# A change to a kernel

A Trainium2 kernel in raw Bass. Each change is traced through the code before it is run; then its result is given, and at the end why.

## The inputs

From the reference program:

~~~python
kernel_name = 'mk_vit_tower_d2_tok_img768_r4_fd49d6'
~~~

The reference program's inputs, by name, type and shape:

~~~text
x: float32 [8, 3, 64, 64]
L0_tok_W0: float32 [64, 48]
L0_tok_b0: float32 [64]
L0_tok_W1: float32 [64, 192]
L0_tok_b1: float32 [64]
L0_tok_W2: float32 [64, 768]
L0_tok_b2: float32 [64]
L0_tok_Wf: float32 [192, 192]
L0_tok_bf: float32 [192]
L0_tok_idx0: int32 [4096]
L0_tok_idx1: int32 [1024]
L0_tok_idx2: int32 [256]
L0_attn_w_in: float32 [576, 192]
L0_attn_w_out: float32 [192, 192]
L0_ffn_router_w: float32 [8, 192]
L0_ffn_w1: float32 [8, 192, 768]
L0_ffn_w2: float32 [8, 768, 192]
L1_attn_W_attn: float32 [192, 576]
L1_attn_b_attn: float32 [576]
L1_attn_P_q: float32 [192, 96]
L1_attn_P_k: float32 [192, 96]
L1_attn_P_v: float32 [192, 96]
L1_attn_W_back: float32 [96, 192]
L1_attn_W_proj: float32 [192, 192]
L1_attn_b_proj: float32 [192]
L1_ffn_Wr: float32 [8, 192]
L1_ffn_W1: float32 [8, 768, 192]
L1_ffn_b1: float32 [8, 768]
L1_ffn_W2: float32 [8, 192, 768]
L1_ffn_b2: float32 [8, 192]
L1_ffn_sW1: float32 [768, 192]
L1_ffn_sb1: float32 [768]
L1_ffn_sW2: float32 [192, 768]
L1_ffn_sb2: float32 [192]
~~~

## The kernel

This version passes the check below. Parts that the changes do not touch are left out, as marked.

~~~python
import concourse.bass as bass
import numpy as np
from concourse import mybir
from contextlib import ExitStack
F32 = mybir.dt.float32
BF16 = mybir.dt.bfloat16
F16 = mybir.dt.float16
I32 = mybir.dt.int32
U32 = mybir.dt.uint32
U8 = mybir.dt.uint8
ALU = mybir.AluOpType
ACT = mybir.ActivationFunctionType
AX = mybir.AxisListType
B, CH, IMG = 8, 3, 64
S, D = 256, 192
T = B * S
P = 128
# ... lines 18 to 20 left out
EMB = 64
H = 12
# ... lines 23 to 25 left out
E, FF = 8, 768
# ... lines 27 to 33 left out
class Chain:
    def __init__(self, eng, sem, turn=None, each=0):
        self.eng, self.sem, self.n, self.turn, self.each = eng, sem, 0, turn, each
    def link(self, ins):
        self.n += 1
        ins.then_inc(self.sem, 1)
        self.eng.wait_ge(self.sem, self.n if self.turn is None else self.turn * self.each + self.n)
    def end(self):
        assert self.n == self.each
class Core:
    def __init__(self, nc, ctx):
        self.nc, self.ctx, self.sems, self.kept, self.done = nc, ctx, [], [], []
# ... lines 46 to 48 left out
        self.identb = self.sb("identb", [P, P], BF16)
# ... lines 50 to 54 left out
    def sb(self, name, shape, dt=F32, ctx=None, side="left"):
        return (ctx or self.ctx).enter_context(self.nc.sbuf_tensor(name, shape, dt, side=side))
# ... lines 57 to 71 left out
    def reuse_semaphores(self, last=False):
# ... lines 73 to 78 left out
class Weigher:
    def __init__(self, c, a, tag, first, last, ctx, buffers=3, stage=None, places=None, pieces=None, early=0, shared=0):
        self.c, self.a, self.first, self.last = c, a, first, last
# ... lines 82 to 128 left out
    def offer(self, dve):
        m = slice(self.first, self.last)
# ... lines 131 to 133 left out
    def reduce(self, pool):
        m = slice(self.first, self.last)
# ... lines 136 to 138 left out
    def scales(self, dve, link):
        m, v = slice(self.first, self.last), self.c.nc.vector
# ... lines 141 to 146 left out
class Pieces:
# ... lines 148 to 173 left out
    def thirds(self, n):
        w = self.WIDTH[n % 2] // self.THIRDS
        return [(self.THIRDS * n + i, slice(i * w, (i + 1) * w), w) for i in range(self.THIRDS)]
    def load(self, sp, n):
        before = [m for m in range(n) if self.PLACE[m] == self.PLACE[n]]
# ... lines 179 to 198 left out
        for i, at, w in self.thirds(n):
# ... lines 200 to 206 left out
        for i, at, w in self.thirds(n):
# ... lines 208 to 246 left out
def embed(c, a, scratch, out, proj, xnT, vf, views, scale_of, weigher):
# ... lines 248 to 252 left out
    with ExitStack() as s:
# ... lines 254 to 259 left out
        r0 = rest[:, T + pixels:T + pixels + 2 * B * EMB].rearrange("p (a b f) -> p a b f", a=2, b=B)
        views_of, at = [], 0
# ... lines 262 to 304 left out
        consts = ((w1[:], "W1"), (wfm[:], "Wfm"), (c.ident[:], "ident"), (bl[:], "bl"), (wfe[:], "Wfe"), (w0[:], "W0"),
                  (w2[:], "W2"), (up2[:], "up2"), (c.identb[:], "identb"), (c.ident16[:], "ident16"))
        LOADS = 16 * len(consts)
        tiles = c.h[:].rearrange("p (b a) d -> p a b d", a=2)
# ... lines 309 to 320 left out
        with nc.Block(no_gpsimd_drain=True) as block:
            @block.sync
            def _(sp):
# ... lines 324 to 328 left out
                for half in range(2):
                    for rows, first in ((slice(EMB, P), 0), (slice(0, EMB), 1)):
                        sp.dma_start(lt[rows, half, first:B:2, :], a["up1"][:, half:half + 1, :]
                                     .to_broadcast([EMB, B // 2, P])).then_inc(raised, 16)
                proj.load(sp)
                sp.wait_ge(zeroed, 1)
                for dst, zeros, width in ((scratch["xn"], zero[:].bitcast(F16), 2 * D), (scratch["h"], zero[:], D),
                                          (out, zero[:], D)):
                    sp.dma_start(dst[T:T + 2 * P].rearrange("(c p) d -> p c d", p=P),
                                 zeros.unsqueeze(1).to_broadcast([P, 2, width])).then_inc(cleared, 16)
# ... lines 339 to 376 left out
            def _(pe):
# ... lines 378 to 409 left out
                def turn_pixels(half, bank):
                    pe.wait_ge(ordered, 3 + half)
                    for m in range(4):
                        last = nc.tensor.transpose(bank[:, m * P:(m + 1) * P],
                                                   r0[:, half, 2 * m:2 * m + 2, :].rearrange("p b f -> p (b f)"),
# ... lines 415 to 505 left out
            def _(act):
# ... lines 507 to 553 left out
                for n in range(2):
                    act.wait_ge(mixed, n + 1)
                    for first in range(2):
                        rows = slice(first * EMB, (first + 1) * EMB)
# ... lines 558 to 611 left out
            def _(dve):
                v = nc.vector
                link = Chain(dve, chain).link
                def order_pixels(half):
                    dve.wait_ge(gathered0[half], 16 * GP)
                    v.tensor_copy(r0[:, half, :, 0:GP * CH].rearrange("p b (j f) -> p b j f", j=GP),
# ... lines 618 to 669 left out
                v.tensor_copy(blw[:], bl[:].unsqueeze(2).to_broadcast([P, 2, P])).then_inc(sown, 1)
                v.tensor_copy(seg[0:EMB, :, :], w0[:].unsqueeze(1).to_broadcast([EMB, B, EMB])).then_inc(planted, 1)
                for half in range(2):
                    v.tensor_copy(r0[:, half, :, 48:64], up2[:, half:half + 1, :].to_broadcast([P, B, 16]))
# ... lines 674 to 684 left out
                for n in range(2):
                    dve.wait_ge(summed, n + 1)
                    for rows, first in ((slice(0, EMB), 1), (slice(EMB, P), 0)):
                        last = v.tensor_tensor(zz[rows, 4 * n + first:4 * n + 4:2, :], pair(po[rows, n]),
                                               zb[rows].unsqueeze(1).to_broadcast([EMB, 2, D]), ALU.add)
# ... lines 690 to 695 left out
                v.tensor_copy(wide[:], most[:].to_broadcast([2, P])).then_inc(widened, 1)
# ... lines 697 to 752 left out
def attention0(c, a, scratch, out, proj, pieces, held):
# ... lines 754 to 756 left out
    with ExitStack() as s:
# ... lines 758 to 771 left out
        with ExitStack() as s1:
# ... lines 773 to 810 left out
            with ExitStack() as s2:
# ... lines 812 to 816 left out
                def score(pe, n, k, padded=None):
                    g, img = n % 3, k % B
                    if img < PADDED:
                        if img and padded:
                            pe.wait_ge(padded, 2 * img)
                        for qt in range(2):
                            for j in range(4):
                                r0, t0 = 32 * j, img * S
                                last = nc.tensor.matmul(pp[:, n % 2, j, qt * S:(qt + 1) * S],
                                                        pad[r0:r0 + HD0, g, t0 + qt * P:t0 + (qt + 1) * P],
                                                        pad[r0:r0 + HD0, 3 + g, t0:t0 + S], start=True, stop=True)
# ... lines 828 to 947 left out
                with nc.Block(no_gpsimd_drain=True) as block:
                    @block.tensor
                    def _(pe):
# ... lines 951 to 953 left out
                        for n in range(2):
                            pe.wait_ge(split, n + 1)
                            for k in range(8):
                                t = 8 * n + k
                                last = nc.tensor.transpose(
                                    pr[n][:, k, :], parts[:, t // 2, t % 2].rearrange("p r h -> p (r h)"),
                                    c.identb[:])
# ... lines 961 to 1041 left out
            with ExitStack() as s2:
# ... lines 1043 to 1059 left out
                with nc.Block(no_gpsimd_drain=True) as block:
# ... lines 1061 to 1066 left out
                    def _(pe):
                        def shift(i, n):
                            j = n % 3
                            pe.wait_ge(raised[j], i * 4 + n // 3)
                            for k in range(2):
                                h = 2 * (n % 6) + k
                                row = rows[:, bass.ds(i * 2 + n // 6, 1), :].to_broadcast([NR * H, 2, S])
# ... lines 1074 to 1097 left out
                        def turn(i, ahead):
# ... lines 1099 to 1105 left out
                        turn(0, 15)
                        for i in range(1, B // 2 - 1):
                            turn(i, 15)
                        turn(B // 2 - 1, 12)
# ... lines 1110 to 1115 left out
                    def _(act):
                        def turn(i):
# ... lines 1118 to 1122 left out
                        turn(0)
                        for i in range(1, B // 2):
                            turn(i)
                    @block.vector
                    def _(dve):
# ... lines 1128 to 1138 left out
                        def turn(i, first=False, last=False):
# ... lines 1140 to 1156 left out
                        turn(0, first=True)
                        for i in range(1, B // 2 - 1):
                            turn(i)
                        turn(B // 2 - 1, last=True)
# ... lines 1161 to 1169 left out
            with ExitStack() as s2:
# ... lines 1171 to 1185 left out
                pb = c.ps("a0_pb", [P, 2, 1024], BF16, s2)
# ... lines 1187 to 1197 left out
                with nc.Block(no_gpsimd_drain=True) as block:
# ... lines 1199 to 1208 left out
                    def _(pe):
                        def turn_context(g):
# ... lines 1211 to 1213 left out
                            for k in range(2):
                                for j in range(4):
                                    last = nc.tensor.transpose(
                                        pb[0:DC, g % 2, (4 * k + j) * P:(4 * k + j + 1) * P],
                                        ci[:, 4 * g + j, k * DC:(k + 1) * DC], c.identb[:])
# ... lines 1219 to 1244 left out
                        for g in range(4):
# ... lines 1246 to 1250 left out
                            for j in range(4):
                                for k in range(2):
                                    last = nc.tensor.transpose(
                                        pb[:, g % 2, j * D + k * DC:j * D + (k + 1) * DC],
                                        ri[:, k, (4 * g + j) * P:(4 * g + j + 1) * P], c.identb[0:DC, 0:DC])
                            last.then_inc(back, 1)
                    @block.scalar
                    def _(act):
# ... lines 1259 to 1264 left out
                        for g in range(2):
                            act.wait_ge(turned, g + 1)
                            act.activation(cT[:, :, g * 512:(g + 1) * 512],
                                           pb[0:DC, g, :].rearrange("p (k t) -> p k t", k=2), ACT.Copy)\
# ... lines 1269 to 1300 left out
                    def _(dve):
# ... lines 1302 to 1312 left out
                        for g in range(4):
                            group = slice(4 * g, 4 * g + 4)
# ... lines 1315 to 1321 left out
                        for g in range(2, 4):
                            dve.wait_ge(turned, g + 1)
                            v.tensor_copy(cT[:, :, g * 512:(g + 1) * 512],
                                          pb[0:DC, g % 2, :].rearrange("p (k t) -> p k t", k=2)).then_inc(taken, 1)
# ... lines 1326 to 1373 left out
                        for n in range(NT // 2):
                            g, j = n // 2, 2 * (n % 2)
                            pair = slice(2 * n, 2 * n + 2)
                            dve.wait_ge(back, g + 1)
                            v.scalar_tensor_tensor(c.h[:, pair, :], pb[:, g % 2, j * D:(j + 2) * D]
# ... lines 1379 to 1389 left out
def experts(c, a, scratch, layer, total_d, prepared=None, following=None, back=None, pieces=None):
# ... lines 1391 to 1402 left out
    with ExitStack() as s:
# ... lines 1404 to 1419 left out
        with ExitStack() as s1:
# ... lines 1421 to 1441 left out
            both = c.sb(f"{L}_both", [P, NT + 1, E], BF16, s1)
# ... lines 1443 to 1510 left out
            with nc.Block(no_gpsimd_drain=True) as block:
# ... lines 1512 to 1574 left out
                def _(pe):
# ... lines 1576 to 1604 left out
                    nc.tensor.matmul(pp, tri[:], both[:], start=True, stop=False)
                    for t in range(NT):
                        last = nc.tensor.matmul(pp[:, t + 1:NT + 1, :], one[:],
                                                both[:, t:t + 1, :].to_broadcast([P, NT - t, E]),
# ... lines 1609 to 1707 left out
                def _(dve):
# ... lines 1709 to 1714 left out
                    v.memset(both[:, NT, :], 0.0)
# ... lines 1716 to 1785 left out
                    def mark(z, at, by):
                        shape = [P, NT, COLS]
                        rows = slice(z * NT, (z + 1) * NT)
                        if at == 0:
                            return v.tensor_tensor(tvals[:, rows, 0, :],
                                                   iota16[:, 0:COLS].unsqueeze(1).to_broadcast(shape),
                                                   by[:, rows].unsqueeze(2).to_broadcast(shape), ALU.is_equal)
                        return v.tensor_tensor(tvals[:, rows, at, :], tvals[:, rows, 0, :],
                                               by[:, rows].unsqueeze(2).to_broadcast(shape), ALU.mult)
# ... lines 1795 to 1803 left out
                    for k in range(2):
                        last = v.tensor_tensor(oh[:, k], iota[:, 0, 0:E].unsqueeze(1).to_broadcast([P, NT, E]),
                                               mf[:, :, k:k + 1].to_broadcast([P, NT, E]), ALU.is_equal)
                    link(last)
                    v.tensor_tensor(both[:, 0:NT, :], oh[:, 0], oh[:, 1], ALU.add).then_inc(chosen, 1)
                    hidden(0, 1, 2, 3)
                    v.tensor_tensor(lg[:], lg[:], mv[:, :, 0:1].to_broadcast([P, NT, E]), ALU.subtract)\
# ... lines 1811 to 1829 left out
                    v.tensor_tensor(rhot, numbers, row16[:].unsqueeze(1).to_broadcast([P, P, 2 * NT]), ALU.is_equal)
# ... lines 1831 to 1852 left out
                    for k in range(3):
                        last = v.tensor_tensor(picked[:, k], hot, table[:, k:k + 1, :].to_broadcast([P, 2 * NT, E]),
# ... lines 1855 to 1884 left out
                    link(v.tensor_tensor(hit[:, 0], iota[:, 0, :].unsqueeze(2).to_broadcast([P, MAXT, E - 1]),
                                         pends[:, 0:E - 1].unsqueeze(1).to_broadcast([P, MAXT, E - 1]), ALU.is_ge))
                    link(v.tensor_tensor(hit[:, 1], iota[:, 1, :].unsqueeze(2).to_broadcast([P, MAXT, E - 1]),
                                         oends[:, 0:E - 1].unsqueeze(1).to_broadcast([P, MAXT, E - 1]), ALU.is_ge))
# ... lines 1889 to 1909 left out
        with ExitStack() as s1:
# ... lines 1911 to 1931 left out
            with nc.Block(no_gpsimd_drain=True) as block:
# ... lines 1933 to 2103 left out
                def _(dve):
# ... lines 2105 to 2112 left out
                    def hidden(i, u):
                        w = 2 * P if large(i, u) else P
                        for n in range(3):
                            third = slice(n * 2 * w, (n + 1) * 2 * w)
# ... lines 2117 to 2171 left out
        self.py = c.ps("sh_py", [P, 2, 512], F32, ctx)
# ... lines 2173 to 2275 left out
        self.nc.vector.scalar_tensor_tensor(self.hT[n % 3][:, 1, q, :], self.pu[:, m % 4, :], self.hidden_scale,
                                            self.hT[n % 3][:, 0, q, :], ALU.mult, ALU.subtract).then_inc(self.hlow, 1)
    def add(self, dve, t):
        h = self.c.h
        dve.wait_ge(self.downed, t + 1)
        self.nc.vector.scalar_tensor_tensor(h[:, t, :], self.py[:, t % 2, 0:D], self.result_unit, h[:, t, :],
                                            ALU.mult, ALU.add).then_inc(self.added, 1)
class Halves:
    WIDTH = (2 * FF, FC * D)
    COUNT, FRONT, RAW, PARTS = 2 * E, 7, 4, 3
    def __init__(self, c, a, scratch, ctx):
        self.c, self.a, self.scratch = c, a, scratch
        self.raw = c.sb("hv_raw", [P, self.RAW, 2 * FF], F32, ctx)
        self.parts = c.sb("hv_parts", [P, self.PARTS, 2, 2 * FF], F16, ctx)
        self.fetched = [c.sem(f"hv_fetched{i}") for i in range(self.RAW)]
        self.put = [c.sem(f"hv_put{i}") for i in range(self.PARTS)]
        self.highs, self.scaled, self.lowered = (c.sem(f"hv_{n}") for n in ("highs", "scaled", "lowered"))
    def tiles(self, n):
        w = self.WIDTH[n % 2]
        return (self.raw[:, n % self.RAW, 0:w], self.parts[:, n % self.PARTS, :, 0:w],
                self.c.scale[:, 2 + n % 2:3 + n % 2])
    def fetch(self, sp, n):
        if n >= self.COUNT:
            return
        if n >= self.RAW:
            sp.wait_ge(self.lowered, n - self.RAW + 1)
        sp.dma_start(self.tiles(n)[0], self.a["m1_w2" if n % 2 else "m1_w1"][n // 2])\
          .then_inc(self.fetched[n % self.RAW], 16)
    def high(self, act, n):
        raw, parts, scale = self.tiles(n)
        act.wait_ge(self.fetched[n % self.RAW], 16 * (n // self.RAW + 1))
        if n >= self.PARTS:
            self.wait_put(act, n - self.PARTS)
        act.activation(parts[:, 0, :], raw, ACT.Identity, scale=scale).then_inc(self.highs, 1)
    def scale(self, act, n):
        raw, parts, scale = self.tiles(n)
        act.wait_ge(self.highs, n + 1)
        act.activation(raw, raw, ACT.Identity, scale=scale).then_inc(self.scaled, 1)
    def low(self, pool, n):
        raw, parts, scale = self.tiles(n)
        pool.wait_ge(self.scaled, n + 1)
        self.c.nc.gpsimd.tensor_tensor(parts[:, 1, :], raw, parts[:, 0, :], ALU.subtract).then_inc(self.lowered, 1)
    def store(self, sp, n):
        sp.wait_ge(self.lowered, n + 1)
        sp.dma_start(self.scratch["w2h" if n % 2 else "w1h"][n // 2].rearrange("p (r w) -> p r w", r=2),
                     self.tiles(n)[1]).then_inc(self.put[n % self.PARTS], 16)
    def wait_put(self, eng, n):
        eng.wait_ge(self.put[n % self.PARTS], 16 * (n // self.PARTS + 1))
class Folded:
    PARTS = 3
    KS = PARTS * HD1
    def __init__(self, c, a, ctx):
        self.c, self.a = c, a
        self.wa = c.sb("a1_wa", [DC, 2, 3, D + 1], F32, ctx)
        self.pm = c.sb("a1_pm", [DC, 2, 3, DK], F32, ctx)
        self.wb = c.sb("a1_wb", [DC, 2, DK], F32, ctx)
# ... lines 2332 to 2338 stand in the diff
        self.top = c.sb("a1_top", [P, 3], F32, ctx)
        wsc = c.sb("a1_wsc", [P, 4], F32, ctx)
        self.wscale, self.wunscale, self.vscale, self.sscale = (wsc[:, i:i + 1] for i in range(4))
    COUNT = 16 * 7
    def signals(self):
        (self.loaded, self.cleared, self.folded, self.wpeaked, self.wreduced, self.wscaled, self.wfolded, self.whigh,
         self.wlow, self.copied, self.chain) = (
            self.c.sem(f"a1f_{n}") for n in ("loaded", "cleared", "folded", "peaked", "reduced", "scaled", "back",
                                             "high", "low", "copied", "chain"))
    def load(self, sp):
        a = self.a
        for dst, name in ((self.wa, "wa"), (self.pm, "pm"), (self.wb, "wb"), (self.wp, "wp"), (self.rowc, "rowc"),
                          (self.mask, "mask")):
            sp.dma_start(dst[:], a[name]).then_inc(self.loaded, 16)
        sp.dma_start(self.wo[DK:DK + 1, :], a["bproj"]).then_inc(self.loaded, 16)
    def copies(self, part, m):
        rows = DC + m
        src = self.wc1[0:rows, part, m, 0:2 * DK].rearrange("p (h d) -> p h d", h=2 * H)
        return src.unsqueeze(2).to_broadcast([rows, 2 * H, self.PARTS, HD1])
    def triple(self, part, m):
        return self.wch[0:DC + m, part, m, :, :, 0:self.KS].rearrange("p r h (c d) -> p (r h) c d", c=self.PARTS)
    def clear(self, pool):
        pool.memset(self.wch, 0.0).then_inc(self.cleared, 1)
    def fold(self, pe, pq):
        pe.wait_ge(self.loaded, self.COUNT)
        for m in range(2):
            M = DC + m
            for r in range(3):
                for k in range(2):
                    last = self.c.nc.tensor.matmul(pq[0:M, m, r * DK:(r + 1) * DK],
                                                   self.wa[:, k, r, m * DC:m * DC + M], self.pm[:, k, r, :],
                                                   start=(k == 0), stop=(k == 1))
            last.then_inc(self.folded, 1)
        for k in range(2):
            last = self.c.nc.tensor.matmul(pq[0:DK, 2, 0:D], self.wb[:, k, :], self.wp[:, k, :],
                                           start=(k == 0), stop=(k == 1))
        last.then_inc(self.folded, 1)
    def high(self, act, pq):
        act.wait_ge(self.folded, 3)
        act.activation(self.wo[0:DK, :], pq[0:DK, 2, 0:D], ACT.Copy).then_inc(self.wfolded, 1)
        act.wait_ge(self.wscaled, 1)
        for m in range(2):
            act.activation(self.wc1[0:DC + m, 0, m, :], pq[0:DC + m, m, 0:3 * DK], ACT.Identity,
                           scale=self.wscale[0:DC + m]).then_inc(self.whigh, 1)
        act.wait_ge(self.cleared, 1)
        for m in range(2):
            act.wait_ge(self.whigh, m + 1)
            act.activation(self.triple(0, m), self.copies(0, m), ACT.Copy).then_inc(self.copied, 1)
        act.wait_ge(self.wfolded, 1)
        act.wait_ge(self.copied, 4)
    def reduce(self, pool):
        pool.wait_ge(self.wpeaked, 1)
        pool.partition_all_reduce(self.wscale, self.top[:, 2:3], P, bass.bass_isa.ReduceOp.max)\
            .then_inc(self.wreduced, 1)
    def low(self, dve, pq):
        v = self.c.nc.vector
# ... lines 2395 to 2411 left out
        link(v.tensor_scalar(self.mask[:], self.mask[:], wscale, wscale, ALU.mult, ALU.mult))
# ... lines 2413 to 2421 left out
def attention1(c, a, scratch, weights, back):
# ... lines 2423 to 2430 left out
    wo, rowc, mask, wch, wc1 = weights.wo, weights.rowc, weights.mask, weights.wch, weights.wc1
    vscale, sscale = weights.vscale, weights.sscale
    with ExitStack() as s:
# ... lines 2434 to 2442 left out
        with ExitStack() as s1:
# ... lines 2444 to 2621 left out
                             .then_inc(xlow, 1)
                        def take(i, z0=0, z1=2 * GROUPS):
                            for z in range(z0, z1):
                                n = i * EACH + z
                                r, g, u = z // GROUPS, z % GROUPS, scores_before(n)
                                dve.wait_ge(masked, u + 1)
                                v.scalar_tensor_tensor((qs, ks)[r][:, g, i * 512:(i + 1) * 512], pq[:, n % 4, :],
                                                       DOWN, him[:, u % 3, :], ALU.mult, ALU.subtract)\
                                 .then_inc(kept, 1)
                        measure(0)
                        norm(0)
                        measure(1)
                        for g in range(2):
                            x_low(g)
                        norm(1)
                        measure(2)
                        take(0, 0, 2)
                        measure(3)
                        take(0, 2, 4)
                        for g in range(2, 4):
                            x_low(g)
                        norm(2)
                        take(0, 4)
                        for g in range(4, 6):
                            x_low(g)
                        norm(3)
                        take(1)
                        for g in range(6, 8):
                            x_low(g)
                        take(2)
                        for n in range(2):
                            weigher.weigh(dve, n)
                        take(3)
                        weigher.offer(dve)
                        weigher.scales(dve, link)
                        dve.wait_ge(kept, 8 * GROUPS)
            with ExitStack() as s2:
                neg = c.sb("a1_neg", [P, B, 2, H], F32, s2)
                parts = c.sb("a1_parts", [P, B, 2, 4, PARTS, GROUPS], F16, s2)
                rows = c.sb("a1_rows", [PARTS * H, T], F16, s2)
                rows_d = scratch["rows"]
                LATE = 5
                SPANS = ((0, LATE), (LATE, B))
                sent = (c.sem("a1r_sent0"), c.sem("a1r_sent1"))
                moved = c.sem("a1r_moved")
                def put_rows(sp, part):
                    t0, t1 = (img * S for img in SPANS[part])
                    sp.dma_start(rows_d[:, t0:t1], rows[:, t0:t1]).then_inc(moved, 16)
                def take_rows(sp, part):
                    t0, t1 = (img * S for img in SPANS[part])
                    sp.wait_ge(moved, 16 * (part + 1))
                    for j in range(4):
                        n = j * PARTS * GROUPS
                        sp.dma_start(qs[32 * j + KS:32 * j + KS + PARTS, :, t0:t1],
                                     rows_d[n:n + PARTS * GROUPS, t0:t1].rearrange("(r g) t -> r g t", r=PARTS))\
# ... lines 2677 to 2684 stand in the diff
                        c.sem(f"a1m_{n}") for n in ("scored", "chain", "split", "turned", "kept", "pchain", "warm"))
                    read = (c.sem("a1m_read0"), c.sem("a1m_read1"))
                    LAST = [GROUPS * img1 - 1 for _, img1 in SPANS]
                    HOMES = (1 - LAST[0] % 2, 0)
                    def bank(part):
                        img0, img1 = SPANS[part]
                        return pa[0:PARTS * H, HOMES[part]].rearrange("r a b -> r (a b)").bitcast(F16)[
                            :, 0:(img1 - img0) * S]
                    with nc.Block(no_gpsimd_drain=True) as block:
                        def split_maxima(eng, g, link, part):
                            img0, img1 = SPANS[part]
                            n = LAST[part]
                            eng.wait_ge(read[n % 2], n // 2 + 1)
                            eng.wait_ge(read[(n - 1) % 2], (n - 1) // 2 + 1)
                            top = neg[:, img0:img1].rearrange("p b t (g j) -> p (b t) g j", j=4)
                            def third(r):
                                return parts[:, img0:img1, :, :, r, :].rearrange("p b t j g -> p (b t) g j")
                            link(g.tensor_scalar(neg[:, img0:img1], neg[:, img0:img1], 1.0 / ROW, None, ALU.mult))
                            for r in range(2):
                                link(g.tensor_copy(third(r), top))
                                link(g.tensor_tensor(top, top, third(r), ALU.subtract))
                            g.tensor_copy(third(2), top).then_inc(split, 1)
                        @block.sync
                        def _(sp):
                            for n in range(Halves.FRONT - 1, Halves.COUNT):
                                halves.store(sp, n)
                                halves.fetch(sp, n + 4)
                                if n == Halves.COUNT - 4:
                                    sp.wait_ge(kept, 1)
                                    put_rows(sp, 0)
                                if n == Halves.COUNT - 3:
                                    take_rows(sp, 0)
                        @block.scalar
                        def _(act):
                            for n in range(Halves.FRONT, Halves.COUNT):
                                halves.high(act, n)
                                halves.scale(act, n)
                                if n == Halves.COUNT - 4:
                                    t0, t1 = (img * S for img in SPANS[0])
                                    act.wait_ge(turned, 1)
                                    act.activation(rows[:, t0:t1], bank(0), ACT.Copy).then_inc(kept, 1)
                            act.wait_ge(kept, 2)
                            act.activation(parts[0:1, 0, 0, 0, 0, 0:1], neg[0:1, 0, 0, 0:1], ACT.Exp)\
                               .then_inc(warm, 1)
                            act.wait_ge(warm, 1)
                        @block.gpsimd
                        def _(pool):
                            for n in range(Halves.FRONT - 1, Halves.COUNT):
                                if n == Halves.COUNT - 5:
                                    split_maxima(pool, nc.gpsimd, Chain(pool, pchain).link, 0)
                                halves.low(pool, n)
                        @block.tensor
                        def _(pe):
                            def score(n):
                                j, img, g = n % 2, n // GROUPS, n % GROUPS
                                pe.wait_ge(read[j], n // 2)
                                if n == LAST[0] + 5:
                                    pe.wait_ge(kept, 1)
                                for qt in range(2):
                                    for hh in range(4):
                                        r0, at0 = 32 * hh, img * S
                                        nc.tensor.matmul(pa[:, j, hh, qt * P:(1 + 2 * qt) * P],
                                                         qs[r0:r0 + KS, g, at0 + qt * P:at0 + (qt + 1) * P],
# ... lines 2748 to 2754 stand in the diff
                                img0, img1 = SPANS[part]
                                pe.wait_ge(split, part + 1)
                                if part == 0:
                                    pe.wait_ge(read[HOMES[0]], (LAST[0] + 3) // 2 + 1)
                                for k, t in enumerate(range(2 * img0, 2 * img1)):
                                    last = nc.tensor.transpose(
                                        bank(part)[:, k * P:(k + 1) * P],
                                        parts[:, t // 2, t % 2].rearrange("p j r g -> p (j r g)"), c.ident16[:])
                                last.then_inc(turned, 1)
                            for n in range(GROUPS * B):
                                score(n)
                                if n == LAST[0] + 4:
                                    turn_maxima(0)
                            turn_maxima(1)
                        @block.vector
                        def _(dve):
                            v = nc.vector
                            link = Chain(dve, chain).link
                            def maxima(n):
                                j, img, g = n % 2, n // GROUPS, n % GROUPS
                                dve.wait_ge(scored, n + 1)
                                for qt in range(2):
                                    last = v.tensor_reduce(
                                        neg[:, img, qt, 4 * g:4 * g + 4], pa[:, j, :, qt * P:(1 + 2 * qt) * P],
                                        AX.X, ALU.max, negate=True)
                                last.then_inc(read[j], 1)
                            def keep_maxima(part):
                                t0, t1 = (img * S for img in SPANS[part])
                                dve.wait_ge(turned, part + 1)
                                v.tensor_copy(rows[:, t0:t1], bank(part)).then_inc(kept, 1)
                            for n in range(GROUPS * B):
                                maxima(n)
                            dve.wait_ge(split, 1)
                            split_maxima(dve, v, link, 1)
                            keep_maxima(1)
                            dve.wait_ge(kept, 2)
                HG = 3
                UNITS = H // HG
                e = c.sb("a1_e", [P, 4, HG, 3 * P], F32, s2)
                flat = c.sb("a1_flat", [P, 2, S], F32, s2)
                inv = c.sb("a1_inv", [P, 2, 2, 4, GROUPS], F32, s2)
                pb = c.ps("a1_pb", [P, 2, HG, 512], F32, s2)
                pc = c.ps("a1_pc", [P, 2, 2, S], F32, s2)
                scored, mixed, copied, turned, inverted, taken = (
                    c.sem(f"a1c_{n}") for n in ("scored", "mixed", "copied", "turned", "inverted", "taken"))
                raised = (c.sem("a1c_raised0"), c.sem("a1c_raised1"))
                with nc.Block(no_gpsimd_drain=True) as block:
                    @block.sync
                    def _(sp):
                        put_rows(sp, 1)
                        take_rows(sp, 1)
                    @block.tensor
                    def _(pe):
                        def score(n):
                            j, img = n % 2, n // UNITS
                            at0 = img * S
                            if n % UNITS == 0 and img in (0, LATE):
                                pe.wait_ge(sent[0 if img == 0 else 1], 16 * 4)
                            pe.wait_ge(raised[j], n // 2)
                            for kt in range(2):
                                for hh in range(HG):
                                    h = HG * (n % UNITS) + hh
                                    r0, g = 32 * (h % 4), h // 4
                                    nc.tensor.matmul(pb[:, j, hh, 2 * kt * P:(2 + kt) * P],
# ... lines 2819 to 2827 stand in the diff
                            pe.wait_ge(raised[n % 2], n // 2 + 1)
                            if n % UNITS == 0 and img >= 2:
                                pe.wait_ge(taken, 2 * (img - 1))
                            for kt in range(2):
                                for hh in range(HG):
                                    h = HG * (n % UNITS) + hh
                                    r0 = 32 * (h % 4)
                                    last = nc.tensor.matmul(pc[r0:r0 + 32, img % 2, 0, kt * P:S],
                                                            columns_of(2 * img + kt, h),
                                                            e[:, n % 4, hh, 2 * kt * P:(2 + kt) * P],
                                                            start=(kt == 0 and h < 4), stop=(kt == 1 and h >= H - 4))
                            last.then_inc(mixed, 1)
                        def turn_context(img):
                            pe.wait_ge(copied, img + 1)
                            for t in range(2):
                                last = nc.tensor.transpose(pc[:, img % 2, 1, t * P:(t + 1) * P],
                                                           flat[:, img % 2, t * P:(t + 1) * P], c.ident[:])
                            last.then_inc(turned, 1)
                        score(0)
                        score(1)
                        for n in range(UNITS * B):
                            if n + 2 < UNITS * B:
                                score(n + 2)
                            mix(n)
                            if n % UNITS == 0 and n > 0:
                                turn_context(n // UNITS - 1)
                        turn_context(B - 1)
                    @block.scalar
                    def _(act):
                        scale = act.alloc_register("a1_scale")
                        act.reg_load(scale, sscale[0:1, :].bitcast(I32))
                        for n in range(UNITS * B):
                            act.wait_ge(scored, n + 1)
                            if n >= 4:
                                act.wait_ge(mixed, n - 3)
                            act.activation(e[:, n % 4], pb[:, n % 2, :, 0:3 * P], ACT.Exp, scale=scale)\
                               .then_inc(raised[n % 2], 1)
                    @block.vector
                    def _(dve):
                        v = nc.vector
                        for img in range(B):
                            j = img % 2
                            dve.wait_ge(mixed, UNITS * (img + 1))
                            v.tensor_copy(flat[:, j, :], pc[:, j, 0, :]).then_inc(copied, 1)
                            dve.wait_ge(turned, img + 1)
                            rows_of = pc[:, j, 1, :].rearrange("p (t j x) -> p t j x", t=2, j=4)[:, :, :, 0:GROUPS * VW]\
                                .rearrange("p t j (u d) -> p t j u d", u=GROUPS)
                            for t in range(2):
                                last = v.reciprocal(inv[:, j, t], rows_of[:, t, :, :, HD1])
                            last.then_inc(inverted, 1)
                            dve.wait_ge(inverted, img + 1)
                            for t in range(2):
                                v.tensor_tensor(cx[:, 2 * img + t].rearrange("p (u j) d -> p j u d", j=4),
                                                rows_of[:, t, :, :, 0:HD1],
                                                inv[:, j, t].unsqueeze(3).to_broadcast([P, 4, GROUPS, HD1]),
                                                ALU.mult).then_inc(taken, 1)
# ... lines 2884 to 2943 left out
        c.reuse_semaphores(last=True)
def interpolation(n_in, n_out):
    pos = np.clip((np.arange(n_out, dtype=np.float32) + np.float32(0.5)) * np.float32(n_in / n_out)
                  - np.float32(0.5), 0, n_in - 1).astype(np.float32)
    low = np.floor(pos).astype(np.int32)
    high = np.minimum(low + 1, n_in - 1)
    w = pos - low
    m = np.zeros((n_in, n_out), np.float32)
    np.add.at(m, (low, np.arange(n_out)), 1.0 - w)
    np.add.at(m, (high, np.arange(n_out)), w)
    return m
def layout(i):
    bfloat16 = np.dtype("bfloat16")
    f = {}
    x = i["x"]
    f["p0"] = x.transpose(2, 3, 0, 1).reshape(4096, B * 3)
    f["p1"] = x.reshape(B, 3, 32, 2, 32, 2).transpose(2, 4, 0, 3, 5, 1).reshape(1024, B * 12)
    f["p2"] = x.reshape(B, 3, 16, 4, 16, 4).transpose(2, 4, 0, 3, 5, 1).reshape(256, B * 48)
    f["idx0"] = i["L0_tok_idx0"].reshape(2, P, GP).transpose(1, 0, 2)
    f["idx1"] = i["L0_tok_idx1"].reshape(64, 2, 8).transpose(1, 0, 2).reshape(P, 8)
    f["idx2"] = i["L0_tok_idx2"].reshape(16, 8, 2).transpose(1, 0, 2).reshape(P, 2)
    f["W0"] = np.concatenate([i["L0_tok_W0"], np.zeros((EMB, 16), np.float32)], 1)
    f["W1"] = i["L0_tok_W1"].reshape(EMB, 2, DC)
    f["W2"] = i["L0_tok_W2"].T.reshape(8, DC, EMB).transpose(1, 0, 2)
    wf = i["L0_tok_Wf"].T.reshape(3, EMB, D)
    f["Wfe"] = np.concatenate([wf[0], wf[2]], 0)
    f["Wfm"] = np.concatenate([wf[1], i["L0_tok_bf"][None]], 0)
    f["bl"] = np.stack([np.concatenate([i["L0_tok_b0"], i["L0_tok_b2"]]),
                        np.concatenate([i["L0_tok_b1"], np.ones(1, np.float32), np.zeros(EMB - 1, np.float32)])], 1)
    f["up1"] = interpolation(64, S).reshape(64, 2, P)
    f["up2"] = interpolation(16, S).T.reshape(2, P, 16).transpose(1, 0, 2)
    f["ident"] = np.eye(P, dtype=np.float32)
    f["identb"] = np.eye(P, dtype=bfloat16)
    f["ident16"] = np.eye(P, dtype=np.float16)
    f["w_in"] = i["L0_attn_w_in"].T.reshape(2, DC, 3 * D).transpose(1, 0, 2)
    f["w_out"] = i["L0_attn_w_out"].T.reshape(2, DC, D).transpose(1, 0, 2)
    f["sel6"] = np.broadcast_to(np.tile(np.eye(H), (6, 1))[:, :, None], (6 * H, H, P)).astype(bfloat16)
    def stacked(w):
        return np.concatenate([w[:, 0:P], np.concatenate([w[:, P:D], w[:, P:D]], 1)], 2)
    def by_row(w):
        return w.reshape(-1, FC, P, D).transpose(0, 2, 1, 3).reshape(-1, P, FC * D)
    f["m0_w1"] = stacked(i["L0_ffn_w1"])
    f["m0_w2"] = by_row(i["L0_ffn_w2"])
    f["m1_w1"] = stacked(i["L1_ffn_W1"].transpose(0, 2, 1))
    f["m1_w2"] = by_row(i["L1_ffn_W2"].transpose(0, 2, 1))
    f["m1_b1"] = i["L1_ffn_b1"].reshape(E, FC, P).transpose(2, 0, 1).reshape(P, E * FC)
    f["sh_w1"] = stacked(i["L1_ffn_sW1"].T[None])
    f["sh_w2"] = by_row(i["L1_ffn_sW2"].T[None])
    f["sh_b1"] = i["L1_ffn_sb1"].reshape(FC, P).T
    shared = (np.arange(E + 1) == E).astype(np.float32)
    f["sh_bb"] = np.concatenate([np.concatenate([i["L1_ffn_b2"], i["L1_ffn_sb2"][None]], 0), shared[:, None],
                                 1 - shared[:, None], np.zeros((E + 1, 1), np.float32)], 1)
    for layer, name in enumerate(("L0_ffn_router_w", "L1_ffn_Wr")):
        f[f"m{layer}_rw"] = stacked(i[name].T[None])[0].reshape(P, 2, E)
    big, small = 2 * T // (2 * P), E - 1
    cols = 2 * big + small
    firsts = np.concatenate([np.arange(big), big + np.arange(small) // 2])
    seconds = np.concatenate([np.full(big, 99), small - 1 - np.arange(small)])
    f["iota"] = np.broadcast_to(np.stack([firsts, seconds]).astype(np.float32), (P, 2, big + small))
    f["empty"] = (T + np.arange(P)[:, None] + P * (np.arange(cols) % 2)).astype(np.float32)
    f["iota16"] = np.broadcast_to(np.arange(P), (P, P)).astype(np.float16)
    f["numbers"] = np.broadcast_to(np.arange(P)[None, :, None], (P, P, 2 * NT)).astype(np.float16).reshape(P, P * 2 * NT)
    f["names"] = (np.tile(np.arange(NT) * P, 2)[None] + np.arange(P)[:, None] - T // 2).astype(np.float16)
    f["tri"] = np.triu(np.ones((P, P)), 1).astype(bfloat16)
    f["one"] = np.ones((P, P), bfloat16)
    wa = np.concatenate([i["L1_attn_W_attn"], i["L1_attn_b_attn"][None]], 0)
    f["wa"] = wa.T.reshape(3, 2, DC, D + 1).transpose(2, 1, 0, 3)
    pm = np.stack([i["L1_attn_P_q"], i["L1_attn_P_k"], i["L1_attn_P_v"]], 1)
    f["pm"] = pm.reshape(2, DC, 3, DK).transpose(1, 0, 2, 3)
    f["wb"] = i["L1_attn_W_back"].T.reshape(2, DC, DK).transpose(1, 0, 2)
# ... lines 3014 to 3020 stand in the diff
    rowc[:, 1] = (row // HD1 == 1) * 2.0 ** -22
    rowc[:, 3] = (row // HD1 == 3) * -(2.0 ** 15)
    f["rowc"] = rowc
    return {k: np.ascontiguousarray(v) for k, v in f.items()}
OUT_SHAPE = (T + 2 * P, D)
SCRATCH = {"rows": ((36, T), F16), "qk": ((2 * D, T), BF16), "qk0": ((2 * D, PADDED * S), F32), "xn": ((T + 2 * P, 2 * D), F16), "h": ((T + 2 * P, D), F32),
           "w1h": ((E, P, 4 * FF), F16), "w2h": ((E, P, 2 * FC * D), F16)}
def kernel(**inputs):
    import concourse.bacc as bacc
    from concourse.bass_utils import run_bass_kernel_spmd as run
    nc = bacc.Bacc("TRN2", target_bir_lowering=False, num_devices=1)
    arrays = {f"in_{k}": v for k, v in layout({k: np.asarray(v) for k, v in inputs.items()}).items()}
    a = {k[3:]: nc.dram_tensor(k, v.shape, mybir.dt.from_np(v.dtype), kind="ExternalInput").ap()
         for k, v in arrays.items()}
    scratch = {k: nc.dram_tensor(f"{k}_d", shape, dt).ap() for k, (shape, dt) in SCRATCH.items()}
    out = nc.dram_tensor("out_h", OUT_SHAPE, F32, kind="ExternalOutput").ap()
    program(nc, a, out, scratch)
    r = run(nc, [arrays], core_ids=[0])
    return r.results[0]["out_h"][0:T].reshape(B, S, D)
~~~

## The check

Each version is built for the chip and then run in the instruction-level simulator with its race detector on. The run must end, and the outputs must be finite and agree with the reference within bounds. A version can fail by a data race, a semaphore race, a deadlock, NaN or inf, wrong values, a read of memory that it has not written, or a refusal by the build. The simulator fills memory that was never written with NaN and refuses most reads of bytes that still belong to an earlier tile.

## Change 1, to the kernel above

~~~diff
--- before.py
+++ after.py
@@ -2332,7 +2332,7 @@
         self.wp = c.sb("a1_wp", [DC, 2, D], F32, ctx)
         self.wo = c.sb("a1_wo", [DK + 1, D], F32, ctx)
         self.rowc = c.sb("a1_rowc", [P, 4], F32, ctx)
-        self.mask = c.sb("a1_mask", [P, 2, P], BF16, ctx)
+        self.mask = c.sb("a1_mask", [P, 5, P], BF16, ctx)
         self.room = c.sb("a1_room", [P, 8 * H * 32 + 12 * DK], F16, ctx)
         self.wch = self.room[0:DC + 1, 0:8 * H * 32].rearrange("p (w k r h d) -> p w k r h d", w=2, k=2, r=2, h=H)
         self.wc1 = self.room[0:DC + 1, 8 * H * 32:].rearrange("p (w k d) -> p w k d", w=2, k=2)
@@ -2677,8 +2677,7 @@
                           .then_inc(sent[part], 16)
                 def diagonal(bank):
                     return bank.rearrange("p (x c) -> p x c", c=S)[:, :, 0:P]
-                def both(major):
-                    return mask[:, major:major + 1, :].to_broadcast([P, 2, P])
+                masks = mask[:, 0:1, :].to_broadcast([P, 2, P])
                 with ExitStack() as s3:
                     pa = c.ps("a1_pa", [P, 2, 4, 512], F32, s3)
                     scored, chain, split, turned, kept, pchain, warm = (
@@ -2748,7 +2747,7 @@
                                                          ks[r0:r0 + KS, g, at0:at0 + P * (qt + 1)],
                                                          start=(qt == 0), stop=False)
                                 for hh in range(4):
-                                    last = nc.tensor.matmul(diagonal(pa[:, j, hh]), c.identb[:], both(0),
+                                    last = nc.tensor.matmul(diagonal(pa[:, j, hh]), c.identb[:], masks,
                                                             start=False, stop=True)
                                 last.then_inc(scored, 1)
                             def turn_maxima(part):
@@ -2819,9 +2818,13 @@
                                                      ks[r0:r0 + KS + PARTS, g, at0 + kt * P:at0 + (kt + 1) * P],
                                                      qs[r0:r0 + KS + PARTS, g, at0 + kt * P:at0 + S],
                                                      start=(kt == 0), stop=False)
-                            for hh in range(HG):
-                                last = nc.tensor.matmul(diagonal(pb[:, j, hh]), c.identb[:], both(1),
-                                                        start=False, stop=True)
+                            for b in range(4):
+                                for hh in range(HG):
+                                    r0 = 32 * ((HG * (n % UNITS) + hh) % 4)
+                                    last = nc.tensor.matmul(
+                                        diagonal(pb[:, j, hh])[:, :, 32 * b:32 * (b + 1)], mask[r0:r0 + 32, 1 + b, :],
+                                        c.identb[r0:r0 + 32, r0:r0 + 32].unsqueeze(1).to_broadcast([32, 2, 32]),
+                                        start=False, stop=(b == 3))
                             last.then_inc(scored, 1)
                         def mix(n):
                             img = n // UNITS
@@ -3014,7 +3017,8 @@
     f["wp"] = i["L1_attn_W_proj"].reshape(2, DC, D).transpose(1, 0, 2)
     f["bproj"] = i["L1_attn_b_proj"][None]
     future = np.triu(np.full((P, P), -1e4 * HD1 ** 0.5 * 2.0 ** -20), 1)
-    f["mask"] = np.stack([future, future.T], 1).astype(bfloat16)
+    by_column = [np.tile(future[32 * b:32 * (b + 1)], (4, 1)) for b in range(4)]
+    f["mask"] = np.stack([future, *by_column], 1).astype(bfloat16)
     row = np.arange(P) % 32
     rowc = np.zeros((P, 4), np.float32)
     rowc[:, 0] = (row // HD1 == 2) * 2.0 ** -22
~~~

### Trace

1. The diff, hunk by hunk.
- Hunk 1: `self.mask` grows from `[P, 2, P]` to `[P, 5, P]` BF16 in SBUF. It is loaded under `loaded` and scaled in `low`.
- Hunk 2: `both(major)` is replaced by `masks = mask[:, 0:1, :].to_broadcast([P, 2, P])`.
- Hunk 3: the maxima pass's mask matmul into `diagonal(pa[:, j, hh])` takes `masks` in place of `both(0)`.
- Hunk 4: the second `score` replaces 3 mask matmuls with 4 × 3 matmuls of K = 32 into `pb[:, j, hh]`. The stationary operand is `mask[r0:r0 + 32, 1 + b, :]`, the moving one a broadcast block of `c.identb`. `scored` rides on the last.
- Hunk 5: the host `f["mask"]` becomes `future` plus four tiled slabs.

2. Shape and load. `future[32 * b:32 * (b + 1)]` is [32, 128], tiled `(4, 1)` to [128, 128]. Five arrays stacked on axis 1 give [128, 5, 128], the tile's shape. `load` moves `dst[:]` whole, still six DMAs plus `bproj`, so 7 × 16 = 112 = `COUNT`. All five slabs are written by that DMA. Per partition the tile goes from 512 to 1280 bytes, 768 more; the SBUF total cannot be formed from the printed lines.

3. Scaling. `v.tensor_scalar(self.mask[:], self.mask[:], wscale, wscale, ...)` covers the whole tile, so slabs 1 to 4 get the same wscale² factor as slab 0. The factor is per partition; `partition_all_reduce(self.wscale, ..., P, max)` puts one value on all 128 partitions, so reading a slab from partitions r0.. instead of from key partitions changes nothing. The lines between the reduce and the scaling (2395 to 2411) are left out. The write lies in an earlier block than the readers, at the place where the old slab 1 was written.

4. Hunks 2 and 3. `both(0)` was `mask[:, 0:1, :].to_broadcast([P, 2, P])`, the very expression now named `masks`. The only other printed caller, `both(1)`, is removed in hunk 4.

5. Values of hunk 4. The matmul computes `lhsT.T @ rhs`. Old: out[k, x, c] = future.T[k, c] = future[c, k]. New, for block b: out[k, x, 32b + c] = Σ_i mask[r0 + i, 1 + b, k] · identb[r0 + i, r0 + c] = mask[r0 + c, 1 + b, k]. By the tiling, row r0 + c of slab 1 + b is future[32b + c], as r0 is a multiple of 32. So out[k, x, 32b + c] = future[32b + c, k], the old value. Test: b = 1, c = 3, k = 40 gives future[35, 40], masked since key 40 follows query 35; k = 30 gives future[35, 30] = 0. One product with 1.0 and 31 zeros is exact.

6. Columns and accumulation bits. `diagonal` views the 512 columns as x = 0, 1 of S = 256 and keeps 0:128, so columns 0:128 and 256:384. Block b writes 32b:32b+32 and 256+32b:256+32b+32; b = 0..3 covers both diagonals once. The score matmuls write `2 * kt * P:(2 + kt) * P`: kt = 0 gives 0:256 with `start=True`, kt = 1 gives 256:384. Does a start clear a neighbour's bits? Each `pb[:, j, hh]` is 512 fp32, one whole 2 KiB bank, six banks in all. The Trainium skill, "PSUM — Partial Sum Buffer", states that a first matmul clears the bits of its own bank only, and that later matmuls add where a bit is set. kt = 1 overwrites and sets its bits. All mask matmuls have `start=False`, M = 128, and land on set bits, so they add. `stop=(b == 3)` closes each bank on its last write.

7. Operand legality. Stationary `mask[r0:r0+32, 1+b, :]` is BF16 [32, 128] in SBUF; moving is BF16 [32, 2, 32] with step 0 on the middle dim, 64 columns, matching the output's [128, 2, 32] fp32. Both start at partition r0 ∈ {0, 32, 64, 96}, the output at partition 0. The Trainium skill, "TensorE: Matmul & The Clock Gate", requires the tile row to match where both operands start, at 0/32/64/96; they share r0. `c.identb` is loaded in `embed` (`consts`), long before.

8. Row tiles and banks. The PSUM page warns that two TensorE writes from different row tiles of one tiling mode into one bank and quadrant collide. Does the new loop put two row tiles on one bank within a trip? The score matmuls use `r0 = 32 * (h % 4)` with `h = HG * (n % UNITS) + hh`; the mask matmuls use the same formula. UNITS = 12 / 3 = 4.
- n = 0: j = 0, h = 0, 1, 2, r0 = 0, 32, 64 for banks hh = 0, 1, 2, in both loops.
- n = 1: j = 1, h = 3, 4, 5, r0 = 96, 0, 32.
- n = 14: j = 0, h = 6, 7, 8, r0 = 64, 96, 0.
- n = 31: j = 1, h = 9, 10, 11, r0 = 32, 64, 96.
Within a trip each bank is written from one row tile only, score and mask alike, and different row tiles go to different banks.

9. Across trips. Bank (0, 0) is written from row 0 at n = 0 and from row 64 at n = 2. `pe.wait_ge(raised[j], n // 2)` at n = 2 needs `raised[0] >= 1`, posted by the Exp of n = 0, which follows `act.wait_ge(scored, 1)`. So the change of row tile is separated by completion of trip 0. At n = 31 the wait is `raised[1] >= 15`, the Exp of n = 29.

10. Completion signal. `last` is the b = 3, hh = 2 matmul. Can an earlier tile (hh = 0, another row group) still be writing when `scored` rises? The TensorE page states that matmuls start and end in program order, so one increment on the last tile is sound. `scored` still rises once per trip, 32 in all, matching `act.wait_ge(scored, n + 1)`. The removed loop held no wait.

11. Neighbours on PE. Before the new loop stand the kt = 1 score matmuls on the same banks with the same row tiles. After it come the next `score` (other j, other banks) or `mix(n)` and `turn_context`, which write `pc`, a separate PSUM tensor of two banks. No new matmul touches `pc`. The Exp running meanwhile reads `pb[:, n % 2]` of the previous trip, the other three banks.

12. Weighing. Values equal the old mask term, shapes and counts agree, and no bank sees two row tiles unsynchronised. The riskiest new access is the K = 32 write into `pb[:, j, hh]`, closed by `r0 = 32 * ((HG * (n % UNITS) + hh) % 4)` matching the score's row tile and by `pe.wait_ge(raised[j], n // 2)` across trips. Residual risks are the 768 extra SBUF bytes and the build's view of the broadcast 32-row operand. The version is expected to pass.

Verdict before the run: it passes the check (chance of passing: 88 in 100).

### Result

The version passed the check. It also gave the right result on a Trainium2 chip.

## Why change 1 passed

A near version failed with a data race:

~~~text
PsumBankConflict: PSUM bank conflict (core 0): PE WRITE(a1_pb) and the earlier PE WRITE(a1_pb) both use PSUM bank 0, partitions 0-31, and nothing orders them: the earlier instruction is PE instruction #3903 and engine PE is only synchronized with PE instructions through #3896. PSUM collision: two Tensor Engine matmuls from different row tiles (stationary operands at SBUF partitions 0 and 32, tiling mode 32x128) write the same PSUM bank quadrant (partitions 0-127 and 0-127) without ordering. The PE array runs different row tiles of one tiling mode concurrently; on trn2 this is NRT error 1004 (PSUM_COLLISION) at 4 or more fp32 columns per matmul and silently wrong sums at 1-2 columns.
[cut]
~~~

From that version to this one (the hunks that bear on the fault; one other is left out):

~~~diff
--- before.py
+++ after.py
@@ -2333,5 +2333,5 @@
         self.wo = c.sb("a1_wo", [DK + 1, D], F32, ctx)
         self.rowc = c.sb("a1_rowc", [P, 4], F32, ctx)
-        self.mask = c.sb("a1_mask", [P, P], BF16, ctx)
+        self.mask = c.sb("a1_mask", [P, 5, P], BF16, ctx)
         self.room = c.sb("a1_room", [P, 8 * H * 32 + 12 * DK], F16, ctx)
         self.wch = self.room[0:DC + 1, 0:8 * H * 32].rearrange("p (w k r h d) -> p w k r h d", w=2, k=2, r=2, h=H)
@@ -2819,12 +2819,11 @@
                                                      qs[r0:r0 + KS + PARTS, g, at0 + kt * P:at0 + S],
                                                      start=(kt == 0), stop=False)
-                            for turn in range(4):
+                            for b in range(4):
                                 for hh in range(HG):
-                                    r0 = 32 * ((HG * (n % UNITS) + hh + turn) % 4)
-                                    own_rows = slice(r0, r0 + 32)
+                                    r0 = 32 * ((HG * (n % UNITS) + hh) % 4)
                                     last = nc.tensor.matmul(
-                                        diagonal(pb[:, j, hh])[:, :, own_rows], mask[own_rows, :],
-                                        c.identb[own_rows, own_rows].unsqueeze(1).to_broadcast([32, 2, 32]),
-                                        start=False, stop=True)
+                                        diagonal(pb[:, j, hh])[:, :, 32 * b:32 * (b + 1)], mask[r0:r0 + 32, 1 + b, :],
+                                        c.identb[r0:r0 + 32, r0:r0 + 32].unsqueeze(1).to_broadcast([32, 2, 32]),
+                                        start=False, stop=(b == 3))
                             last.then_inc(scored, 1)
                         def mix(n):
@@ -3019,5 +3018,6 @@
     f["bproj"] = i["L1_attn_b_proj"][None]
     future = np.triu(np.full((P, P), -1e4 * HD1 ** 0.5 * 2.0 ** -20), 1)
-    f["mask"] = future.astype(bfloat16)
+    by_column = [np.tile(future[32 * b:32 * (b + 1)], (4, 1)) for b in range(4)]
+    f["mask"] = np.stack([future, *by_column], 1).astype(bfloat16)
     row = np.arange(P) % 32
     rowc = np.zeros((P, 4), np.float32)
~~~

The risk lay in the new K = 32 mask matmuls into `pb[:, j, hh]`, each slice one whole PSUM bank of 512 fp32. The deciding rule comes from the Trainium skill, "PSUM — Partial Sum Buffer", and the message repeats it: matmuls from different row tiles of one tiling mode must not write the same bank and quadrant without ordering.

The line that keeps it is `r0 = 32 * ((HG * (n % UNITS) + hh) % 4)`, the same row tile as the score matmuls' `32 * (h % 4)`. At n = 0 banks hh = 0, 1, 2 are written from rows 0, 32, 64 only. Since r0 no longer follows the column block, the host tiles each 32-row slab four times, so `mask[r0:r0 + 32, 1 + b, :]` holds block b at any r0. Between trips, `pe.wait_ge(raised[j], n // 2)` orders the change of row tile.

The near version added `+ turn` to that formula. At n = 0, hh = 0, bank 0 was written from row 0 at turn 0 and from row 32 at turn 1, with no wait between. That matches the message's partitions 0 and 32 on bank 0. The later write, unnumbered in the message, is likely the turn 1 matmul, and #3903 likely a row 0 write of that trip.

The trace in hindsight. Step 8 decided it by matching the mask loop's r0 to the score loop's for n = 0, 1, 14 and 31, and step 9 closed the change of row tile between trips with `raised[j]`. Step 3 rested on left-out lines of `low`, and step 2 left the SBUF total unformed. The pass settles the doubts of step 12: the 768 extra bytes fit and the build accepted the broadcast 32-row operand; the chip run also gave the right result.

To carry over. When a full-height matmul into a PSUM bank is split into 32-row matmuls, list for each bank the start partitions of all 32-row writes between two PE waits that cover the completion of the writes before them, and check that they are one value.
